# A change to a kernel

A Trainium2 kernel in raw Bass. Each change is traced through the code before it is run; then its result is given, and at the end why.

## The inputs

From the reference program:

~~~python
kernel_name = 'mk_seq_postln_d1_jaxref_r8_22b9d2'
_drawn_inputs = setup_inputs
def setup_inputs(seed: int=0):
    np.random.seed(seed)
    _w = jnp.asarray
    def _L0_attn_setup():
        import jax, jax.numpy as jnp
        import numpy as np
        B, S, E, H = (8, 128, 128, 16)
        EPS = 0.001
        key = jax.random.key(seed)
        ks = jax.random.split(key, 5)
        x = jax.random.normal(ks[0], (B, S, E), dtype=jnp.float32)
        Wq = jax.random.normal(ks[1], (E, E), dtype=jnp.float32) * 0.02
        Wk = jax.random.normal(ks[2], (E, E), dtype=jnp.float32) * 0.02
        Wv = jax.random.normal(ks[3], (E, E), dtype=jnp.float32) * 0.02
        rel_table = jax.random.normal(ks[4], (2 * S - 1, H), dtype=jnp.float32) * 0.02
        gamma = jnp.ones((E,), dtype=jnp.float32)
        beta = jnp.zeros((E,), dtype=jnp.float32)
        return {'x': x, 'Wq': Wq, 'Wk': Wk, 'Wv': Wv, 'rel_table': rel_table, 'gamma': gamma, 'beta': beta}
    _L0_attn_in = _L0_attn_setup()
    def _L0_ffn_setup():
        import jax, jax.numpy as jnp
        import numpy as np
        TOP_K = 4
        key = jax.random.key(seed)
        ks = jax.random.split(key, 5)
        B, T, D = (2, 128, 128)
        P, PD = (32, 32)
        return {'x': jax.random.normal(ks[0], (B, T, D), dtype=jnp.float32), 'hasher_w': jax.random.normal(ks[1], (PD, D), dtype=jnp.float32) * 0.03, 'keys': jax.random.normal(ks[2], (P, PD), dtype=jnp.float32) * 0.1, 'values_down': jax.random.normal(ks[3], (P, D, PD), dtype=jnp.float32) * 0.01, 'values_up': jax.random.normal(ks[4], (P, PD, D), dtype=jnp.float32) * 0.01, 'scale': jnp.full((1,), 0.1, dtype=jnp.float32)}
    _L0_ffn_in = _L0_ffn_setup()
    _d = {'L0_attn_x': _L0_attn_in['x'], 'L0_attn_Wq': _L0_attn_in['Wq'], 'L0_attn_Wk': _L0_attn_in['Wk'], 'L0_attn_Wv': _L0_attn_in['Wv'], 'L0_attn_rel_table': _L0_attn_in['rel_table'], 'L0_attn_gamma': _L0_attn_in['gamma'], 'L0_attn_beta': _L0_attn_in['beta'], 'L0_ffn_hasher_w': _L0_ffn_in['hasher_w'], 'L0_ffn_keys': _L0_ffn_in['keys'], 'L0_ffn_values_down': _L0_ffn_in['values_down'], 'L0_ffn_values_up': _L0_ffn_in['values_up'], 'L0_ffn_scale': _L0_ffn_in['scale']}
    _x0 = _d['L0_attn_x']
    _d['L0_attn_x'] = jax.random.normal(jax.random.fold_in(jax.random.key(seed), 1), (4, 512, 128), dtype=_x0.dtype)
    del _x0
    return _d
def setup_inputs(seed=0):
    import zlib
    import numpy as np
    out = dict(_drawn_inputs(seed))
    spreads = {'L0_attn_gamma': (1.0, 0.2), 'L0_attn_beta': (0.0, 0.1)}
    factors = {'L0_attn_Wq': 8.0,
     'L0_attn_Wk': 8.0,
     'L0_ffn_hasher_w': 42.005,
     'L0_ffn_keys': 41.407,
     'L0_ffn_values_down': 44.173,
     'L0_ffn_values_up': 40.714}
    for name, (base, spread) in spreads.items():
        noise = np.random.default_rng([zlib.crc32(name.encode()), seed]).standard_normal(out[name].shape)
        drawn = base * np.exp(spread * noise) if base else spread * noise
        out[name] = jnp.asarray(drawn.astype(out[name].dtype))
    for name, factor in factors.items():
        out[name] = (out[name] * factor).astype(out[name].dtype)
    return out
~~~

## The kernel

This version passes the check below. Parts that the changes do not touch are left out, as marked.

~~~python
import concourse.bass as bass
from concourse import mybir
from contextlib import ExitStack
def bass_postln_attention_product_key_ffn(nc, x, w_q, w_k, w_v, rel_table, gamma, beta,
                                          hasher_w, keys, values_down, values_up, ffn_scale, out):
    F32, BF16 = mybir.dt.float32, mybir.dt.bfloat16
    ALU, ACT, AX = mybir.AluOpType, mybir.ActivationFunctionType, mybir.AxisListType
    B, S, E = x.shape
    H = rel_table.shape[1]
    D = E // H
    P = 128
    C = S // P
# ... lines 13 to 15 left out
    NE, PD = keys.shape
    NJ = P // PD
    FJ = NE // NJ
# ... lines 19 to 23 left out
    SCORE_SCALE = float(E) ** -0.5
    LEAD = 7
    EARLY = (LEAD - 1) * C
    HPB = S // H
    LAST = rel_table.shape[0] - 1
    NWIN = S
    TILE = 32
    EPS_ATTENTION, EPS_LN = 1e-3, 1e-5
    FILLER, MARK = -3.0e38, 3.0e38
    def constant_from(h):
        return min(max(-(-(LAST - S + HPB + HPB * h) // HPB), 0), H)
    CG = sum(constant_from((g + 1) * J - 1) == 0 for g in range(G))
    assert B % 2 == 0 and CG == G - 2
    assert all(S - 1 - HPB * g * J + (C - 1) * P // H + HPB * constant_from((g + 1) * J - 1) < NWIN
               for g in range(CG, G)) and NWIN - P >= LAST and constant_from(H - 1) < H
    ctx = ExitStack()
    with ctx:
        def sb(name, shape, dt=F32):
            return ctx.enter_context(nc.sbuf_tensor(name, shape, dt))
# ... lines 43 to 46 left out
        ident, ident_bf = sb("ident", [P, P]), sb("ident_bf", [P, P], BF16)
        minus_half = sb("minus_half", [P, C])
        wq_sb, wk_sb, wv_sb = sb("wq_sb", [P, E]), sb("wk_sb", [P, E]), sb("wv_sb", [P, E])
        gamma_sb, beta_sb = sb("gamma_sb", [P, E]), sb("beta_sb", [P, E])
        hasher_sb, keys_sb, keys_t = sb("hasher_sb", [PD, E]), sb("keys_sb", [NE, PD]), sb("keys_t", [PD, NE])
        sim_w = sb("sim_w", [P, NE])
        down_sb = sb("down_sb", [P, NE, PD])
        up_sb = sb("up_sb", [P, FJ, E])
# ... lines 55 to 57 left out
        x_sb = sb("x_sb", [P, B, C, E])
        x_t = sb("x_t", [P, 2, S])
        parts = sb("parts", [P, B, 2, PARTS, S], BF16)
        resid = sb("resid", [P, 2, 2, S])
        v_all = sb("v_all", [P, C, H, B, D])
        v_cur = sb("v_cur", [P, C, H, TILE])
        q_stack, k_stack = sb("q_stack", [P, H, S], BF16), sb("k_stack", [P, H, S], BF16)
# ... lines 65 to 68 left out
        probs = sb("probs", [P, 2, J, S])
        o_sb = sb("o_sb", [P, S])
        rsum = sb("rsum", [P, C, J, 2])
        attn = sb("attn", [P, C, E])
        bias_t = sb("bias_t", [P, 2, S])
        bias_v = sb("bias_v", [P, C, H, B, D])
        z = sb("z", [P, C, E])
        stats, mv = sb("stats", [P, C, 6]), sb("mv", [P, C, 2])
# ... lines 77 to 83 stand in the diff
        wsum, winv = sb("wsum", [P, C]), sb("winv", [P, C])
        w_tok, w_res = sb("w_tok", [P, C, NE]), sb("w_res", [P, C, NE])
        w_parts, w_t = sb("w_parts", [P, C, PARTS, NE], BF16), sb("w_t", [PARTS * NE, S], BF16)
        spread = sb("spread", [PARTS * NE, FJ, NJ, PD], BF16)
        w_rows = sb("w_rows", [P, FJ, S])
        tanh_sb = sb("tanh_sb", [P, 3, S])
        hid = sb("hid", [P, FJ, S])
        y, y_out = sb("y", [P, C, E]), sb("y_out", [P, C, E])
        st_ps = pb("st_ps", [P, 3, S])
        sm_ps = pb("sm_ps", [P, 2, S])
        ov_ps = pb("ov_ps", [P, S])
        mi_ps = pb("mi_ps", [P, S])
        si_ps = pb("si_ps", [P, S])
        stack_dram = nc.dram_tensor("stack_dram", [B, 2, H, D * PARTS * PARTS, S], BF16, kind="Internal").ap()
# ... lines 98 to 119 left out
        misc_ready, misc_done, hidden_made = sem("misc_ready"), sem("misc_done"), sem("hidden_made")
        side_ready, side_done = sem("side_ready"), sem("side_done")
        dve_step, pool_step, act_step = sem("dve_step"), sem("pool_step"), sem("act_step")
        spread_made, w_split, w_chain = sem("spread_made"), sem("w_split"), sem("w_chain")
        tail_spread, tail_copied = sem("tail_spread"), sem("tail_copied")
        tail_made, late_step, late_pool = sem("tail_made"), sem("late_step"), sem("late_pool")
        tail_down, tail_normed = sem("tail_down"), sem("tail_normed")
        tail_up, tail_y, half_made = sem("tail_up"), sem("tail_y"), sem("half_made")
        weighed, tail_weighed = sem("weighed"), sem("tail_weighed")
        y_made, y_stored = sem("y_made"), sem("y_stored")
        def maxima_of(t, u, more):
# ... lines 131 to 147 stand in the diff
            return is_misc(n) and n[:4] != "down"
        def is_side(n):
            return n in SIDE
        FIRST, SECOND, EVERY, LAST_ONE, TAIL = ((True, False, True, False), (True, True, True, False), (True,) * 4,
                                                (True, True, False, True), (False, True, False, True))
        KINDS = [FIRST, SECOND] + [EVERY] * (B - 3) + [LAST_ONE, TAIL]
        def here(n, attention, experts, more, late):
            if n in SPREAD and not attention:
                return False
            return (late if n[:2] == "up" else attention if n in OWN else experts) and (more or n != "shift0")
        def jobs_at(kind, u):
            return (SHORT_JOBS if kind == SECOND else TAIL_JOBS if kind == TAIL else JOBS).get(u, ([], []))
        def jobs_of(kind):
            return [n for u in range(U) for half in jobs_at(kind, u) for n in half if here(n, *kind)]
        def job(t, name, counted):
            before = 0 if counted is is_side else 1
            before += sum(counted(n) for kind in KINDS[:t] for n in jobs_of(kind))
            if t == B + 1:
                return before + 1
            names = jobs_of(KINDS[t])
            return before + sum(counted(n) for n in names[:names.index(name) + 1])
        def shift_job(t, g, counted):
            if g:
                return job(t, f"shift{g}", counted)
            return 1 if is0(t) else job(t - 1, "shift0", counted)
        FIRST_HALF, SECOND_HALF = range(C // 2), range(C // 2, C)
# ... lines 174 to 176 left out
        def hidden_count(f, j):
            return f * FJ + (TAIL_DOWN.index(j) if f == B - 1 else j) + 1
# ... lines 179 to 182 left out
        def tail_y_bank(c, width=S // 2):
            first = c % 2 * P
            return (si_ps[:, first:first + width] if c < C // 2 else st_ps[:, 0, first:first + width])
        def tail_bank(j):
            return [ov_ps[:, :], mi_ps[:, :], sm_ps[:, 0, :], sm_ps[:, 1, :]][j % 4]
        def score_bank(k):
            return 1 if k == U * J - 1 else k % 3
        def scores_since(k):
            return next(n for n in range(1, 5) if score_bank((k - n) % (U * J)) == score_bank(k))
        DVE_STEPS = ["astats", "amv", "bstats", "bmv", "top", "taken", "marked", "wexp", "wsum", "winv", "w"]
        LATE_STEPS = ["cstats", "cmv"]
        POOL_STEPS = ["bias", "aeps", "acentre", "apow", "ascale", "gamma", "resid", "beps", "bcentre", "bpow",
                      "bscale", "sdiff"]
        LATE_POOL = ["ceps", "ccentre", "cpow"]
        ACT_STEPS = ["tanh0", "tanh1", "sexp"] + [f"tanh{j}" for j in range(2, FJ)]
        def dve_at(f, name):
            names = LATE_STEPS if name in LATE_STEPS else DVE_STEPS
            return f * len(names) + (names.index(name) + 1)
        POOL_TAIL, LATE_POOL_TAIL = ["aeps", "apow", "beps", "bpow", "sdiff"], ["ceps", "cpow"]
        def pool_at(f, name):
            if name in LATE_POOL:
                if f < B - 2:
                    return f * len(LATE_POOL) + (LATE_POOL.index(name) + 1)
                return (B - 2) * len(LATE_POOL) + (f - (B - 2)) * len(LATE_POOL_TAIL) + (LATE_POOL_TAIL.index(name) + 1)
            return f * len(POOL_STEPS) + ((POOL_TAIL if f == B - 1 else POOL_STEPS).index(name) + 1)
        ACT_TAIL = ["tanh0", "sexp"] + [f"tanh{j}" for j in TAIL_DOWN[1:]]
        def act_at(f, name):
            return f * len(ACT_STEPS) + ((ACT_TAIL if f == B - 1 else ACT_STEPS).index(name) + 1)
        def prep_banks(b):
            return [(st_ps[:, 0, :], st_ps[:, 1, :], st_ps[:, 2, :]), (ov_ps[:, :], mi_ps[:, :], si_ps[:, :])][b % 2]
# ... lines 213 to 223 left out
        def half_of(rows, half):
            return rows[half * (S // 2):(half + 1) * (S // 2)].rearrange("(c p) e -> p c e", p=P)
        block = ctx.enter_context(nc.Block())
        @block.sync
        def _(sp):
# ... lines 229 to 236 left out
            def load_shift(t, g):
                sp.wait_ge(misc_done, shift_job(t, g, is_kept))
# ... lines 239 to 246 left out
            sp.dma_start(beta_sb[:], bass.AP(beta.tensor, 0, [[0, P], [1, E]])).then_inc(beta_loaded, 16)
# ... lines 248 to 272 left out
            sp.dma_start(gamma_sb[:], bass.AP(gamma.tensor, 0, [[0, P], [1, E]])).then_inc(rows_loaded, 16)
# ... lines 274 to 276 left out
            sp.dma_start(up_sb[:], values_up.rearrange("(j n) p d -> (n p) j d", j=FJ)).then_inc(experts_loaded, 16)
            def round_(t, attention, experts, more, late):
                if attention:
                    if not is0(t):
                        load_slice(t, G - 1)
                    load_shift(t, 1)
                    for b in [1] if t == 0 else range(2, B) if t == 1 else []:
                        sp.wait_ge(parts_written[b], 2 * PARTS * 16)
                    if more:
                        load_slice(t + 1, 0)
# ... lines 287 to 298 stand in the diff
                if attention and more:
                    load_slice(t + 1, 2)
                    load_shift(t + 1, 0)
            def store(f):
                sp.wait_ge(y_made, f + 1)
                apart(sp)
                sp.dma_start(out[f].rearrange("(c p) e -> p c e", p=P), y_out[:]).then_inc(y_stored, 16)
            rounds(sp, round_)
            store(B - 2)
# ... lines 308 to 312 left out
        def _(pool):
            def split_shift(t, g):
                n, m = t * G + g, neg_max[:, g % 2, :]
                pool.wait_ge(max_ready, n * (J * C) + J * C)
                if not (is0(t) and g == 0):
                    pool.wait_ge(misc_ready, shift_job(t, g - 1, is_misc) if g else shift_job(t - 1, G - 1, is_misc))
# ... lines 319 to 334 left out
            def norm(f, k, eps, dst, src, centre=True):
                made, done = (late_step, late_pool) if k == "c" else (dve_step, pool_step)
                m, v, scale = (late_mv, late_veps, late_rstd) if k == "c" else (mv, veps, rstd)
                pool.wait_ge(made, dve_at(f, k + "mv"))
                apart(pool)
                nc.gpsimd.tensor_scalar(v[:], m[:, :, 1], eps, None, ALU.add).then_inc(done, 1)
                if centre:
                    nc.gpsimd.tensor_tensor(dst, src, m[:, :, 0:1].to_broadcast([P, C, E]), ALU.subtract) \
                        .then_inc(done, 1)
                pool.wait_ge(done, pool_at(f, k + "eps"))
                nc.gpsimd.tensor_tensor(scale[:], v[:], minus_half[:], ALU.pow).then_inc(done, 1)
                if centre:
                    pool.wait_ge(done, pool_at(f, k + "pow"))
                    return nc.gpsimd.tensor_tensor(dst, dst, scale[:].unsqueeze(2).to_broadcast([P, C, E]), ALU.mult)
            def weigh(f, t, j):
                pool.wait_ge(hidden_made, hidden_count(f, j))
                if t < B:
                    pool.wait_ge(side_done, job(t, f"w{j}", is_side))
# ... lines 353 to 355 left out
            def split_weights(f):
                pool.wait_ge(dve_step, dve_at(f, "w"))
                if f:
                    pool.wait_ge(side_ready, job(f, "wt", is_side))
# ... lines 360 to 372 left out
            nc.gpsimd.memset(ident[:], 0.0).then_inc(consts_made, 1)
            pool.wait_ge(consts_made, 1)
            nc.gpsimd.affine_select(out=ident[:], in_=ident[:], compare_op=ALU.not_equal, fill=1.0, base=0,
# ... lines 376 to 382 left out
            nc.gpsimd.memset(sim[:, :, NE:], FILLER)
# ... lines 384 to 386 left out
            nc.gpsimd.tensor_copy(ident_bf[:], ident[:]).then_inc(consts_made, 1)
# ... lines 388 to 394 left out
            for b in range(B):
                pool.wait_ge(prep_mm, 4 * b + 1)
                nc.gpsimd.tensor_tensor(x_sb[:, b], x_sb[:, b], beta_sb[:].unsqueeze(1).to_broadcast([P, C, E]),
# ... lines 398 to 407 left out
            for i in range(PARTS):
                rows = slice(i * NE, (i + 1) * NE)
# ... lines 410 to 412 left out
                nc.gpsimd.tensor_copy(spread[rows], ident[rows, rows].rearrange("r (j n) -> r j n", j=FJ).unsqueeze(3)
                                      .to_broadcast([NE, FJ, NJ, PD])).then_inc(spread_made, 1)
            pool.wait_ge(spread_made, PARTS)
            def round_(t, attention, experts, more, late):
                f = t - 1
                if attention and not is0(t):
                    fetch_values(t, G - 1)
                if experts and attention:
                    pool.wait_ge(misc_done, job(t, f"o{PAIRS - 1}", is_kept))
                    nc.gpsimd.tensor_tensor(z[:].rearrange("p c (h d) -> p c h d", d=D),
                                            attn[:].rearrange("p c (h d) -> p c h d", d=D),
                                            bias_v[:, :, :, f, :], ALU.add).then_inc(pool_step, 1)
                if attention:
                    split_shift(t, 1)
                if experts:
                    norm(f, "a", EPS_ATTENTION, z[:], z[:]).then_inc(pool_step, 1)
                    pool.wait_ge(pool_step, pool_at(f, "ascale"))
                    nc.gpsimd.tensor_tensor(z[:], z[:], gamma_sb[:].unsqueeze(1).to_broadcast([P, C, E]),
# ... lines 431 to 443 stand in the diff
                    pool.wait_ge(dve_step, dve_at(f, "top"))
                    nc.gpsimd.tensor_tensor(sdiff[:], sim[:, :, 0:NE], top[:, :, 0:1].to_broadcast([P, C, NE]),
                                            ALU.subtract).then_inc(pool_step, 1)
                if attention:
                    if more:
                        fetch_values(t + 1, 1)
# ... lines 450 to 455 stand in the diff
                    if more:
                        fetch_values(t + 1, 2)
                        split_shift(t + 1, 0)
                    if experts:
                        for j in range(FJ // 2, FJ):
                            weigh(f, t, j)
            def late_norm(f):
                pool.wait_ge(y_stored, f * 16 + 1)
                norm(f, "c", EPS_LN, y_out[:], y[:]).then_inc(y_made, 1)
            rounds(pool, round_)
            f = B - 1
            norm(f, "a", EPS_ATTENTION, None, None, centre=False)
            norm(f, "b", EPS_LN, None, None, centre=False)
            norm(f - 1, "c", EPS_LN, None, None, centre=False)
            pool.wait_ge(dve_step, dve_at(f, "top"))
            nc.gpsimd.tensor_tensor(sdiff[:], sim[:, :, 0:NE], top[:, :, 0:1].to_broadcast([P, C, NE]),
                                    ALU.subtract).then_inc(pool_step, 1)
# ... lines 473 to 475 left out
            norm(f, "c", EPS_LN, None, None, centre=False)
            pool.wait_ge(late_pool, pool_at(f, "cpow"))
            pool.wait_ge(y_stored, f * 16 + 1)
            for c in SECOND_HALF:
# ... lines 480 to 483 left out
        def _(act):
            def copy(dst, src, scale=1.0):
                return nc.scalar.activation(dst, src, ACT.Copy, scale=scale)
            def middle_parts(b):
                for a in range(2):
                    act.wait_ge(*((last_resid, a + 1) if b == B - 1 else (resid_made, 2 * b + a + 1)))
                    copy(parts[:, b, a, 1, :], resid[:, b % 2, a]).then_inc(mid_made if b else first_mid, 1)
            for b in range(B):
                turned, q_made, k_made = prep_banks(b)
                act.wait_ge(prep_mm, 4 * b + 1)
                copy(x_t[:, b % 2, :], turned).then_inc(prep_copied, 1)
                if b >= 2:
                    middle_parts(b - 1)
                for a, made in enumerate((q_made, k_made)):
                    act.wait_ge(prep_mm, 4 * b + 2 + a)
                    copy(parts[:, b, a, 0, :], made).then_inc(prep_copied, 1)
                    if b == B - 1:
                        act.wait_ge(low_made, split_count(b - 2, a))
                        copy(resid[:, 1, a], made).then_inc(last_copied, 1)
# ... lines 503 to 505 left out
                copy(v_all[:, :, :, b, :].rearrange("p c h d -> p (c h) d"),
                     turned.rearrange("p (n d) -> p n d", d=D)).then_inc(prep_copied, 1)
            act.wait_ge(table_mm, 1)
            copy(rel_t[:], st_ps[:, 0, :]).then_inc(table_copied, 1)
            act.wait_ge(table_mm, 2)
            copy(keys_t[:], st_ps[0:PD, 1, 0:NE]).then_inc(table_copied, 1)
            act.wait_ge(table_mm, 3)
            copy(sim_w[:], st_ps[:, 2, 0:NE]).then_inc(table_copied, 1)
            middle_parts(B - 1)
            def bias_copy(g):
# ... lines 516 to 521 left out
                copy(turned[:, 0:n, :], made)
                copy(turned[:, n:, :], made[:, n - 1:n, :].to_broadcast([P, H - n, HPB])).then_inc(bias_copied, 1)
            def bias_keep(g):
                act.wait_ge(bias_turned, g - CG + 1)
                copy(bias_v[:, :, g * J:(g + 1) * J].rearrange("p c j b d -> p c (j b d)"),
                     bias_banks(g)[1].rearrange("p (c n) -> p c n", c=C)).then_inc(bias_kept, 1)
            def bias_spread():
                act.wait_ge(bias_mm, 1)
                n = CG * J * B * D
                copy(bias_v[:, :, 0:CG * J].rearrange("p c h b d -> p c (h b d)"),
                     st_ps[:, 2, 0:n].unsqueeze(1).to_broadcast([P, C, n])).then_inc(bias_kept, 1)
            def shift_copy(t, g):
                act.wait_ge(misc_ready, shift_job(t, g, is_misc))
                if not (is0(t) and g == 0):
                    act.wait_ge(shift_loaded[(g - 1) % G], 16 * (t if g == 0 else t + 1))
                copy(shift_rows[:, :], mi_bf[0:PARTS * J * C, 0:P]).then_inc(misc_done, 1)
            mi_bf, si_bf = mi_ps[:, :].bitcast(BF16), si_ps[:, :].bitcast(BF16)
# ... lines 539 to 547 left out
            copy(half_scale[:], scale_sb[:], 0.5).then_inc(table_copied, 1)
# ... lines 549 to 554 left out
                                     scale=SCORE_SCALE).then_inc(probs_ready, 1)
            def o_copy(t, n, in_round):
                act.wait_ge(pv_done, t * U + 2 * C * (n + 1))
                if not (is0(t) and n == 0):
                    name = f"o{(n - 1) % PAIRS}"
                    act.wait_ge(*((side_ready, job(in_round, name, is_side)) if is_side(name) else
                                  (misc_ready, job(in_round, name, is_misc))))
                copy(o_sb[:], ov_ps[:]).then_inc(o_copied, 1)
# ... lines 563 to 574 stand in the diff
                    copy(w_t[:], si_bf[0:PARTS * NE, 0:S]).then_inc(side_done, 1)
                elif name in SPREAD:
                    j = int(name[1:])
                    act.wait_ge(side_ready, job(t, name, is_side))
                    if t > 1:
                        act.wait_ge(weighed, hidden_count(f - 1, j))
                    copy(w_rows[:, j], si_ps[:]).then_inc(side_done, 1)
                else:
                    act.wait_ge(misc_ready, job(t, name, is_misc))
                    j = int(name[4:])
                    nc.scalar.activation(tanh_sb[:, j % 3, :], mi_ps[:], ACT.Tanh, scale=0.5).then_inc(act_step, 1)
            def round_(t, attention, experts, more, late):
                def copies(half):
                    for name in half:
                        if name.startswith("shift") and here(name, attention, experts, more, late):
                            shift_copy(*((t, int(name[5:])) if name != "shift0" else (t + 1, 0)))
                        elif name in ("x1t", "sim", "wt") + SPREAD or name.startswith("down"):
                            if here(name, attention, experts, more, late):
                                expert_copy(t, name)
                for u in range(U):
                    before, behind = jobs_at((attention, experts, more, late), u)
                    if attention:
# ... lines 597 to 600 left out
                    if u == 2 * C and attention:
                        o_copy(t, 0, t)
                    copies(before)
                    if u == 8 and experts:
                        act.wait_ge(pool_step, pool_at(t - 1, "sdiff"))
                        nc.scalar.activation(sexp[:], sdiff[:], ACT.Exp).then_inc(act_step, 1)
                    if attention:
# ... lines 608 to 614 left out
            act.wait_ge(side_ready, job(B - 1, "o0", is_side))
            copy(o_sb[:], ov_ps[:]).then_inc(o_copied, 1)
            expert_copy(B, "x1t")
            expert_copy(B, "sim")
            tail_gate(0)
            act.wait_ge(pool_step, pool_at(B - 1, "sdiff"))
            nc.scalar.activation(sexp[:], sdiff[:], ACT.Exp).then_inc(act_step, 1)
# ... lines 622 to 627 left out
            expert_copy(B, "wt")
            tail_gate(6)
            for n, j in enumerate(TAIL_POOL):
                act.wait_ge(tail_spread, j + 1)
                copy(w_rows[:, j], tail_bank(j)).then_inc(tail_copied, 1)
# ... lines 633 to 636 left out
        def _(dve):
# ... lines 638 to 662 left out
            def attend(t, n, in_round):
                name = f"o{n}"
                if is_side(name):
                    dve.wait_ge(side_ready, job(in_round, name, is_side))
                else:
                    dve.wait_ge(misc_ready, job(in_round, name, is_misc))
                bank, done = (si_ps, side_done) if is_side(name) else (mi_ps, misc_done)
                o = bank[:].rearrange("p (c j k w) -> p c j k w", c=C, j=J, k=2)
# ... lines 671 to 678 left out
            def add_bias(f, part):
                heads = slice(part.start // D, part.stop // D)
                dve.wait_ge(side_done if part.start == 0 else misc_done,
                            job(f, "o0", is_side) if part.start == 0 else job(f + 1, f"o{PAIRS - 1}", is_kept))
                nc.vector.tensor_tensor(z[:, :, part].rearrange("p c (h d) -> p c h d", d=D),
                                        attn[:, :, part].rearrange("p c (h d) -> p c h d", d=D),
                                        bias_v[:, :, heads, f, :], ALU.add).then_inc(tail_made, 1)
            def norm_buffers(k):
                return (late_stats, late_mv, late_step) if k == "c" else (stats, mv, dve_step)
# ... lines 688 to 704 left out
            def flat(a):
                return a[:].rearrange("p c n -> p (c n)")
            def hidden(t, j):
                dve.wait_ge(act_step, act_at(t - 1, f"tanh{j}"))
                nc.vector.scalar_tensor_tensor(out=hid[:, j], in0=tanh_sb[:, j % 3, :], scalar=1.0, in1=mi_ps[:],
                                               op0=ALU.add, op1=ALU.mult).then_inc(hidden_made, 1)
            def find_top(f):
                for c in range(C):
                    i = nc.vector.max(top[:, c, :], sim[:, c, 0:NE])
# ... lines 714 to 716 left out
            def mark(f, chunks):
                after(f, "taken")
                for c in chunks:
                    i = nc.vector.match_replace(marked[:, c, :], taken[:, c, :], sim[:, c, :], MARK)
                if c == C - 1:
                    step(i)
            def weights_of_marked(f):
                after(f, "marked")
                dve.wait_ge(act_step, act_at(f, "sexp"))
                step(nc.vector.scalar_tensor_tensor(out=wexp[:], in0=marked[:, :, 0:NE], scalar=MARK, in1=sexp[:],
# ... lines 727 to 729 left out
            def share(f):
# ... lines 731 to 733 left out
                step(nc.vector.scalar_tensor_tensor(out=w_tok[:], in0=wexp[:], scalar=half_scale[:, 0:1],
                                                    in1=winv[:].unsqueeze(2).to_broadcast([P, C, NE]),
                                                    op0=ALU.mult, op1=ALU.mult))
            def expert_steps(t, u, s, attention, late):
                f = t - 1
                at = (u, s)
                if at == (1, 0):
                    attend(f, PAIRS - 1, t)
                elif at == (1, 3):
                    dve.wait_ge(pool_step, pool_at(f, "bias"))
                    stats_of(f, "a", z, FIRST_HALF)
                elif at == (2, 0):
# ... lines 746 to 775 stand in the diff
                stats_of(f, "c", y, chunks)
            def round_(t, attention, experts, more, late):
                for u in range(U):
                    maxima = maxima_of(t, u, more) if attention else []
# ... lines 780 to 795 stand in the diff
            rounds(dve, round_)
            def weigh(j):
                dve.wait_ge(hidden_made, hidden_count(B - 1, j))
                dve.wait_ge(tail_spread, j + 1)
                nc.vector.tensor_tensor(hid[:, j], hid[:, j], tail_bank(j), ALU.mult).then_inc(tail_weighed, 1)
            def tail_hidden(j):
                dve.wait_ge(act_step, act_at(B - 1, f"tanh{j}"))
                nc.vector.scalar_tensor_tensor(out=hid[:, j], in0=tail_tanh(j), scalar=1.0, in1=tail_down_bank(j),
# ... lines 804 to 806 left out
            add_bias(f, slice(E // 2, E))
# ... lines 808 to 811 left out
            for c in range(C):
                i = nc.vector.scalar_tensor_tensor(out=z[:, c, :], in0=z[:, c, :], scalar=mv[:, c, 0:1], in1=gamma_sb[:],
# ... lines 814 to 816 left out
            dve.wait_ge(pool_step, pool_at(f, "apow"))
            for c in range(C):
                i = nc.vector.scalar_tensor_tensor(out=z[:, c, :], in0=z[:, c, :], scalar=rstd[:, c:c + 1],
                                                   in1=x_sb[:, f, c, :], op0=ALU.mult, op1=ALU.add)
            i.then_inc(tail_made, 1)
            dve.wait_ge(tail_made, 4)
            stats_of(f, "b", z)
            mv_of(f, "b")
            late_y(f - 1, B)
# ... lines 826 to 835 stand in the diff
            share(f)
            tail_hidden(0)
            tail_hidden(1)
            tail_hidden(2)
            tail_hidden(3)
            tail_hidden(7)
            tail_hidden(4)
            weigh(0)
# ... lines 844 to 850 left out
            dve.wait_ge(late_pool, pool_at(f - 1, "cpow"))
            dve.wait_ge(y_stored, (f - 1) * 16 + 1)
            for c in range(C):
                i = nc.vector.tensor_scalar(y_out[:, c, :], y[:, c, :], late_mv[:, c, 0:1], late_rstd[:, c:c + 1],
                                            ALU.subtract, ALU.mult)
            i.then_inc(y_made, 1)
            dve.wait_ge(y_made, B - 1)
            for half, chunks in enumerate((FIRST_HALF, SECOND_HALF)):
# ... lines 859 to 865 stand in the diff
                    i = nc.vector.bn_stats(late_stats[:, c, :], y[:, c, :])
                i.then_inc(tail_y, 1)
                dve.wait_ge(tail_y, 2 * half + 2)
                for c in chunks:
                    i = nc.vector.bn_aggr(late_mv[:, c, :], late_stats[:, c, :])
            i.then_inc(late_step, 2)
            dve.wait_ge(late_pool, pool_at(f, "cpow"))
            dve.wait_ge(y_stored, f * 16 + 1)
            for c in FIRST_HALF:
# ... lines 875 to 878 left out
        def _(pe):
            mi_bf, si_bf = mi_ps[:, :].bitcast(BF16), si_ps[:, :].bitcast(BF16)
            pitch = rel_t[:, :].ap[0][0]
            def prep(b):
# ... lines 883 to 889 left out
                for c in range(C):
                    i = nc.tensor.transpose(turned[:, c * P:(c + 1) * P], x_sb[:, b, c, :], ident[:])
# ... lines 892 to 942 left out
            def turn(dst, src, idn):
                return nc.tensor.transpose(dst, src, idn)
            def up(f, j, in_round):
                if j == 0:
                    count = job(in_round, f"up{FJ - 1}", is_side) - 1
                    if count > 0:
                        pe.wait_ge(side_done, count)
                pe.wait_ge(weighed, hidden_count(f, j))
                for c in range(C):
                    i = nc.tensor.matmul(si_ps[:, c * P:(c + 1) * P], hid[:, j, c * P:(c + 1) * P], up_sb[:, j, :],
                                         start=(j == 0 and c == 0), stop=(j == FJ - 1), skip_group_check=True)
                if j == FJ - 1:
                    i.then_inc(side_ready, 1)
            def tail_up_part(j, c):
                return nc.tensor.matmul(tail_y_bank(c, P), hid[:, j, c * P:(c + 1) * P], up_sb[:, j, :],
                                        start=(j == 0 and c % 2 == 0), stop=(j == FJ - 1), skip_group_check=True)
            def tail_up_ready(j):
                if j in TAIL_VECTOR:
                    pe.wait_ge(tail_weighed, TAIL_VECTOR.index(j) + 1)
                else:
                    pe.wait_ge(weighed, (B - 1) * FJ + TAIL_POOL.index(j) + 1)
# ... lines 964 to 967 left out
            def misc(t, name, kind):
                f = t - 1
                if name.startswith("up"):
                    up(t - 2, int(name[2:]), t)
                    return
                bank, ready = (si_ps, side_ready) if is_side(name) else (mi_ps, misc_ready)
                if is_side(name):
                    count = job(t, name, is_side) - 1
                    if count > 0:
                        pe.wait_ge(side_done, count)
                else:
                    count = job(t, name, is_kept)
                    pe.wait_ge(misc_done, count - 1 if is_kept(name) else count)
                    names = [n for n in jobs_of(kind) if is_misc(n)]
# ... lines 982 to 984 left out
                if name.startswith("o"):
                    n = int(name[1:])
                    pe.wait_ge(o_copied, (f if n == PAIRS - 1 else t) * PAIRS + n + 1)
                    for c in range(C):
                        i = turn(bank[:, c * P:(c + 1) * P], o_sb[:, c * P:(c + 1) * P], ident[:])
                elif name.startswith("shift"):
                    g = int(name[5:])
                    pe.wait_ge(shift_split, (t + 1 if g == 0 else t) * G + g + 1)
                    i = turn(mi_bf[:, 0:P], shift_parts[:].rearrange("p i n -> p (i n)"), ident_bf[:])
                elif name == "x1t":
                    if t < B:
                        pe.wait_ge(pool_step, pool_at(f, "bscale"))
# ... lines 997 to 1005 stand in the diff
                elif name == "wt":
                    pe.wait_ge(w_split, f + 1)
                    pe.wait_ge(spread_made, PARTS)
                    for c in range(C):
                        i = turn(si_bf[0:PARTS * NE, c * P:(c + 1) * P], w_parts[:, c].rearrange("p i n -> p (i n)"),
                                 ident_bf[:])
                elif name in SPREAD:
                    pe.wait_ge(side_done, job(t, "wt", is_side))
                    i = spread_weights(bank[:, :], int(name[1:]))
                else:
# ... lines 1016 to 1018 left out
                    i = nc.tensor.matmul(mi_ps[:], down_sb[:, j * NJ:(j + 1) * NJ, :], x1_t[:],
                                         start=True, stop=True)
                i.then_inc(ready, 1)
            def spread_weights(bank, j):
                return nc.tensor.matmul(bank, spread[:, j].rearrange("r n p -> r (n p)"), w_t[:], start=True, stop=True)
# ... lines 1024 to 1034 left out
            for n in range(NWIN // P):
                i = turn(st_ps[:, 0, n * P:(n + 1) * P], rel_win[:, n, :], ident[:])
# ... lines 1037 to 1039 left out
            turn(st_ps[0:PD, 1, 0:NE], keys_sb[:], ident[0:NE, 0:NE]).then_inc(table_mm, 1)
            early_maxima(1)
            pe.wait_ge(table_copied, 2)
            nc.tensor.matmul(st_ps[:, 2, 0:NE], hasher_sb[:], keys_t[:], start=True, stop=True).then_inc(table_mm, 1)
# ... lines 1044 to 1050 left out
            def bias_turn(g):
                pe.wait_ge(bias_copied, g - CG + 1)
                pe.wait_ge(bias_kept, g - CG + 1) if g == CG else pe.wait_ge(bias_copied, 2)
                for c in range(C):
                    i = turn(bias_banks(g)[1][:, c * P:(c + 1) * P], bias_t[:, g % 2, c * P:(c + 1) * P], ident[:])
                i.then_inc(bias_turned, 1)
            for g in range(CG, G):
# ... lines 1058 to 1060 left out
                for kc in range(C):
                    for j in range(J):
                        h = g * J + j
                        window = bass.AP(rel_t, S - 1 - HPB * h + (P // H) * kc, [[pitch, P], [HPB, n], [-1, HPB]])
# ... lines 1065 to 1069 left out
                if g == CG:
# ... lines 1071 to 1074 left out
                    turn(mi_bf[:, 0:P], shift_parts[:].rearrange("p i n -> p (i n)"), ident_bf[:]) \
                        .then_inc(misc_ready, 1)
# ... lines 1077 to 1082 left out
            def round_(t, attention, experts, more, late):
                kind = (attention, experts, more, late)
# ... lines 1085 to 1088 left out
                for u in range(U):
                    before, behind = jobs_at(kind, u)
                    todo = maxima_of(t, u, more) if attention else []
# ... lines 1092 to 1094 left out
                    def score(*heads):
                        for j in heads:
                            if attention:
                                scores(t, u, j)
                    spread = not any(here(n, *kind) and n[:2] in ("do", "up") for n in jobs_at(kind, u - 1)[1])
# ... lines 1100 to 1103 left out
                    if u and attention:
                        values(t, u - 1)
                    elif u == 0 and experts:
# ... lines 1107 to 1113 left out
            def keep_running(bank, n):
                for _ in range(n):
                    nc.tensor.matmul(bank, ident_bf[:], k_stack[:, 0, :], start=True, stop=True)
            def tail_spreading(j):
                spread_weights(tail_bank(j), j).then_inc(tail_spread, 1)
            def tail_first_layer(j):
                nc.tensor.matmul(tail_down_bank(j), down_sb[:, j * NJ:(j + 1) * NJ, :], x1_t[:],
# ... lines 1121 to 1123 left out
            pe.wait_ge(hidden_made, hidden_count(f - 1, FJ - 1))
            pe.wait_ge(o_copied, B * PAIRS)
            for c in range(C):
                i = turn(mi_ps[:, c * P:(c + 1) * P], o_sb[:, c * P:(c + 1) * P], ident[:])
            i.then_inc(misc_ready, 1)
            for j in range(FJ):
                up(f - 1, j, B)
            keep_running(st_ps[:, 0, :], 8)
            misc(B, "x1t", TAIL)
            keep_running(st_ps[:, 0, :], 3)
            misc(B, "sim", TAIL)
# ... lines 1135 to 1144 left out
            misc(B, "wt", TAIL)
            pe.wait_ge(hidden_made, hidden_count(f, 2))
            tail_first_layer(6)
            pe.wait_ge(side_done, job(B, "wt", is_side))
# ... lines 1149 to 1164 left out
            for j in range(FJ - CHUNKED, FJ):
                tail_up_ready(j)
            for chunks in (FIRST_HALF, SECOND_HALF):
                for j in range(FJ - CHUNKED, FJ):
# ... lines 1169 to 1188 left out
~~~

## The check

Each version is built for the chip and then run in the instruction-level simulator with its race detector on. The run must end, and the outputs must be finite and agree with the reference within bounds. A version can fail by a data race, a semaphore race, a deadlock, NaN or inf, wrong values, a read of memory that it has not written, or a refusal by the build. The simulator fills memory that was never written with NaN and refuses most reads of bytes that still belong to an earlier tile. The race detector takes semaphore waits and drains, with what follows from them, as order. Queue order serves between TensorE's matmuls and transposes, except in the row-tile case below; on another engine it does not order a compute instruction's write after an earlier compute instruction's read, whatever the distance. It also counts as data races, when nothing orders them, two engines on one PSUM bank and 32-partition quadrant, reads included; two matmuls from different row tiles of one tiling mode into one bank and quadrant; and two Pool instructions in which different Q7 cores both read or both write the same 16 partitions, the cores being counted from each operand's start partition. A wait on an engine's compute instruction covers its earlier compute instructions. Most reads of SBUF or PSUM bytes last written under another tensor's name are refused, padding included.

## Change 1, to the kernel above

~~~diff
--- before.py
+++ after.py
@@ -77,7 +77,7 @@
         late_stats, late_mv = sb("late_stats", [P, C, 6]), sb("late_mv", [P, C, 2])
         late_veps, late_rstd = sb("late_veps", [P, C]), sb("late_rstd", [P, C])
         veps, rstd = sb("veps", [P, C]), sb("rstd", [P, C])
-        x1, x1_t = sb("x1", [P, C, E]), sb("x1_t", [P, S])
+        x1, x1_t = sb("x1", [P, 2, C, E]), sb("x1_t", [P, S])
         sim, top, taken = sb("sim", [P, C, NE + 8 - TOPK]), sb("top", [P, C, 8]), sb("taken", [P, C, 8])
         sdiff, sexp = sb("sdiff", [P, C, NE]), sb("sexp", [P, C, NE])
         marked, wexp = sb("marked", [P, C, NE + 8 - TOPK]), sb("wexp", [P, C, NE])
@@ -131,17 +131,19 @@
             if t == 0 and u < C:
                 return [divmod(k, C) for k in range(EARLY + u * (C + 1), EARLY + (u + 1) * (C + 1))]
             return [(u + LEAD, c) for c in range(C) if more or u + LEAD < U]
-        JOBS = {0: (["up0", "up1"], ["o1"]), 1: (["up2", "up3"], []), 2: (["shift1", "up4"], ["up5"]),
-                3: (["up6"], ["up7"]), 4: ([], []), 5: ([], ["x1t"]),
-                6: (["shift2", "sim"], ["down0"]), 7: ([], ["down1"]), 8: ([], ["o0", "down2"]),
-                9: (["shift3"], ["down3"]), 10: ([], ["wt", "down4"]), 11: (["w0"], ["down5", "w1"]),
-                12: (["w2"], ["down6", "w3"]), 13: (["w4"], ["down7", "w5"]), 14: (["shift0", "w6"], []),
-                15: ([], ["w7"])}
-        SHORT_JOBS = {**JOBS, 5: ([], []), 6: (["x1t", "shift2"], ["sim", "down0"])}
+        JOBS = {0: (["up0"], ["o1"]), 1: (["up1"], []), 2: (["shift1"], ["up2"]), 3: (["up3"], []), 4: (["up4"], []),
+                5: (["up5"], ["x1t"]), 6: (["shift2", "up6"], ["sim"]), 7: (["up7"], ["down0"]), 8: ([], ["down1"]),
+                9: (["shift3"], ["down2"]), 10: (["o0"], ["down3"]), 11: (["wt"], ["down4"]), 12: (["w0"], ["down5", "w1"]),
+                13: (["w2"], ["down6", "w3"]), 14: (["shift0", "w4"], ["down7", "w5"]), 15: (["w6"], ["w7"])}
+        SHORT_JOBS = {**JOBS, 5: ([], []), 6: (["x1t", "shift2"], ["sim"])}
         TAIL_JOBS = {0: (["o1"], [f"up{j}" for j in range(FJ)]), 5: ([], ["x1t"]), 6: (["sim"], []), 11: ([], ["wt"])}
         OWN = ("shift0", "shift1", "shift2", "shift3", "o0")
         SPREAD = tuple(f"w{j}" for j in range(FJ))
-        SIDE = ("x1t", "sim", "o0", "wt", f"up{FJ - 1}") + SPREAD
+        SIDE = ("o0", "wt", f"up{FJ - 1}") + SPREAD
+        STATS_B, TOP, LATE_Y = (4, 0), (7, 1), (9, 2)
+        def after_at(at, n=1):
+            k = at[0] * C + at[1] + n
+            return k // C, k % C
         def is_misc(n):
             return n[:2] != "up" and n not in SIDE
         def is_kept(n):
@@ -287,12 +289,12 @@
                     load_shift(t, 2)
                     if is0(t):
                         write_parts(2, slice(0, H), parts_written[2])
-                if late:
-                    store(t - 2)
                 if attention and more:
                     load_slice(t + 1, 1)
                 if attention:
                     load_shift(t, 3)
+                if late:
+                    store(t - 2)
                 if is0(t):
                     for b in range(3, B):
                         write_parts(b, slice(0, H), parts_written[b])
@@ -431,13 +433,9 @@
                                             ALU.mult).then_inc(pool_step, 1)
                     pool.wait_ge(pool_step, pool_at(f, "gamma"))
                     nc.gpsimd.tensor_tensor(z[:], z[:], x_sb[:, f], ALU.add).then_inc(pool_step, 1)
-                    if late:
-                        pool.wait_ge(side_done, job(t, f"up{FJ - 1}", is_side))
-                    norm(f, "b", EPS_LN, x1[:], z[:]).then_inc(pool_step, 1)
+                    norm(f, "b", EPS_LN, x1[:, f % 2], z[:]).then_inc(pool_step, 1)
                 if attention:
                     split_shift(t, 2)
-                    if late:
-                        late_norm(t - 2)
                     if more:
                         fetch_values(t + 1, 0)
                 if experts:
@@ -450,6 +448,8 @@
                     split_shift(t, 3)
                 if experts:
                     split_weights(f)
+                    if late:
+                        late_norm(t - 2)
                     for j in range(FJ // 2):
                         weigh(f, t, j)
                 if attention:
@@ -563,12 +563,12 @@
             def expert_copy(t, name):
                 f = t - 1
                 if name == "x1t":
-                    act.wait_ge(side_ready, job(t, name, is_side))
-                    copy(x1_t[:], si_ps[:]).then_inc(side_done, 1)
+                    act.wait_ge(misc_ready, job(t, name, is_misc))
+                    copy(x1_t[:], mi_ps[:]).then_inc(misc_done, 1)
                     return
                 if name == "sim":
-                    act.wait_ge(side_ready, job(t, name, is_side))
-                    copy(sim[:, :, 0:NE], si_ps[:, 0:C * NE].rearrange("p (c n) -> p c n", c=C)).then_inc(side_done, 1)
+                    act.wait_ge(misc_ready, job(t, name, is_misc))
+                    copy(sim[:, :, 0:NE], mi_ps[:, 0:C * NE].rearrange("p (c n) -> p c n", c=C)).then_inc(misc_done, 1)
                     return
                 if name == "wt":
                     act.wait_ge(side_ready, job(t, name, is_side))
@@ -746,30 +746,32 @@
                     stats_of(f, "a", z, SECOND_HALF)
                 elif at == (2, 1):
                     mv_of(f, "a")
-                elif at == ((3, 1) if late else (4, 2)):
+                elif at == (STATS_B if late else (4, 2)):
                     dve.wait_ge(pool_step, pool_at(f, "resid"))
                     stats_of(f, "b", z, FIRST_HALF)
-                elif at == ((3, 2) if late else (4, 3)):
+                elif at == (after_at(STATS_B) if late else (4, 3)):
                     stats_of(f, "b", z, SECOND_HALF)
-                elif at == ((3, 3) if late else (5, 0)):
+                elif at == (after_at(STATS_B, 2) if late else (5, 0)):
                     mv_of(f, "b")
-                elif at == ((6, 3) if late else (7, 0)):
-                    dve.wait_ge(side_done, job(t, "sim", is_side))
+                elif at == TOP:
+                    dve.wait_ge(misc_done, job(t, "sim", is_kept))
                     apart(dve)
                     find_top(f)
-                elif at == (7, 1):
+                elif at == after_at(TOP):
                     mark(f, FIRST_HALF)
-                elif at == (7, 2):
+                elif at == after_at(TOP, 2):
                     mark(f, SECOND_HALF)
-                elif at == (8, 2):
+                elif at == (8, 3):
                     weights_of_marked(f)
-                elif at == (8, 3):
+                elif at == (9, 1):
                     share(f)
+                if s == 0 and 8 <= u < 8 + FJ:
+                    hidden(t, u - 8)
                 if s == 0 and 7 <= u < 7 + FJ:
                     hidden(t, u - 7)
             def late_y(f, in_round):
                 dve.wait_ge(side_ready, job(in_round, f"up{FJ - 1}", is_side))
-                nc.vector.scalar_tensor_tensor(out=flat(y), in0=flat(x1), scalar=2.0, in1=si_ps[:],
+                nc.vector.scalar_tensor_tensor(out=flat(y), in0=x1[:, f % 2].rearrange("p c e -> p (c e)"), scalar=2.0, in1=si_ps[:],
                                                op0=ALU.mult, op1=ALU.add).then_inc(side_done, 1)
             def late_stats_of(f, in_round, chunks=range(C)):
                 dve.wait_ge(side_done, job(in_round, f"up{FJ - 1}", is_side))
@@ -780,16 +782,18 @@
                     for s in range(C):
                         for pos_c in maxima[s:s + 1] if s < C - 1 else maxima[s:]:
                             maximum(t, *pos_c)
-                        if attention and (u, s) == (10, 1):
+                        if attention and (u, s) == (11, 1):
                             attend(t, 0, t)
                             if not more:
                                 add_bias(t, slice(0, E // 2))
                         if late and attention:
-                            if (u, s) == (4, 0):
+                            if (u, s) == LATE_Y:
                                 late_y(t - 2, t)
-                            elif (u, s) in ((4, 1), (4, 2)):
-                                late_stats_of(t - 2, t, FIRST_HALF if s == 1 else SECOND_HALF)
-                            elif (u, s) == (4, 3):
+                            elif (u, s) == after_at(LATE_Y):
+                                late_stats_of(t - 2, t, FIRST_HALF)
+                            elif (u, s) == after_at(LATE_Y, 2):
+                                late_stats_of(t - 2, t, SECOND_HALF)
+                            elif (u, s) == after_at(LATE_Y, 3):
                                 mv_of(t - 2, "c")
                         if experts:
                             expert_steps(t, u, s, attention, late)
@@ -826,10 +830,10 @@
             late_stats_of(f - 1, B)
             dve.wait_ge(pool_step, pool_at(f, "bpow"))
             for c in range(C):
-                nc.vector.tensor_scalar(x1[:, c, :], z[:, c, :], mv[:, c, 0:1], rstd[:, c:c + 1],
+                nc.vector.tensor_scalar(x1[:, f % 2, c, :], z[:, c, :], mv[:, c, 0:1], rstd[:, c:c + 1],
                                         ALU.subtract, ALU.mult).then_inc(tail_normed, 1)
             mv_of(f - 1, "c")
-            dve.wait_ge(side_done, job(B, "sim", is_side))
+            dve.wait_ge(misc_done, job(B, "sim", is_kept))
             find_top(f)
             mark(f, range(C))
             weights_of_marked(f)
@@ -859,7 +863,7 @@
                 dve.wait_ge(tail_up, half + 1)
                 part = slice(half * (C // 2), (half + 1) * (C // 2))
                 nc.vector.scalar_tensor_tensor(out=y[:, part].rearrange("p c e -> p (c e)"),
-                                               in0=x1[:, part].rearrange("p c e -> p (c e)"), scalar=2.0,
+                                               in0=x1[:, f % 2, part].rearrange("p c e -> p (c e)"), scalar=2.0,
                                                in1=tail_y_bank(part.start), op0=ALU.mult, op1=ALU.add).then_inc(tail_y, 1)
                 dve.wait_ge(tail_y, 2 * half + 1)
                 for c in chunks:
@@ -997,9 +1001,9 @@
                     for c in range(C):
                         if t == B:
                             pe.wait_ge(tail_normed, c + 1)
-                        i = turn(bank[:, c * P:(c + 1) * P], x1[:, c, :], ident[:])
+                        i = turn(bank[:, c * P:(c + 1) * P], x1[:, f % 2, c, :], ident[:])
                 elif name == "sim":
-                    pe.wait_ge(side_done, job(t, "x1t", is_side))
+                    pe.wait_ge(misc_done, job(t, "x1t", is_kept))
                     for c in range(C):
                         i = nc.tensor.matmul(bank[:, c * NE:(c + 1) * NE], x1_t[:, c * P:(c + 1) * P], sim_w[:],
                                              start=True, stop=True)
~~~

### Trace

1. Hunks in order.
 - `x1` grows to `[P, 2, C, E]`, adding 2 KiB per partition.
 - `JOBS` and `SHORT_JOBS` are re-timed. "x1t" and "sim" leave `SIDE`, so they move from `si_ps` to `mi_ps` and from `side_*` to `misc_*`. `STATS_B`, `TOP`, `LATE_Y` and `after_at` are added.
 - SP: `store(t - 2)` moves behind `load_shift(t, 3)`.
 - Pool: the wait on `up7` before norm "b" goes. The norm writes `x1[:, f % 2]`. `late_norm` moves behind `split_weights`.
 - ACT: the x1t and sim copies read `mi_ps`.
 - DVE: step positions move, a second `hidden` line appears, `late_y` reads `x1[:, f % 2]`, and `attend(t, 0)` moves to (11, 1).
 - Tail: `x1` is indexed by f, and the sim wait is on `misc_done`.
 - PE: x1t transposes `x1[:, f % 2]`; sim waits `misc_done`.

2. Sizes: S=512, P=128, C=4, NE=PD=32, so NJ=4, FJ=8. H=16 heads, B=4. The job tables give U=16 units. Rounds: t=0 FIRST, t=1 SECOND, t=2 EVERY, t=3 LAST_ONE, then the tail.

3. `x1` double buffering. Does norm "b" of f overwrite rows that `late_y(f-1)` still needs? f=1 writes slot 1 and `late_y(0)` reads slot 0. At f=2, slot 0 is rewritten in round 3; `late_y(0)` ran in round 2 at (9, 2). DVE later in round 2 increments `dve_step` for "w" of f=1 at (10, ...) or (9, 1). If share is at (9, 1), it precedes (9, 2) and does not cover it, but the round-3 "amv" step, on which norm "a" waits, comes after `late_y` on DVE. So `pool.wait_ge(made, dve_at(f, k + "mv"))` closes it.

4. Bank move of x1t and sim. x1t reaches `mi_ps` through `misc`, whose wait is `count - 1` of `misc_done` for kept jobs. `is_kept` excludes only names beginning "down". ACT increments `misc_done` for x1t and sim, and "sim" waits `job(t, "x1t", is_kept)`. Counts follow `jobs_of`, derived from the same tables. down0 follows sim on the misc sequence and waits its copy. In the tail, the order o1, x1t, sim is also the order of `TAIL_JOBS`. These agree.

5. `store` and `late_norm`. `store(0)` waits `y_made`, which Pool gives after `split_weights`, in turn after DVE "w" at (9, 1) and "cmv" at (9, 2)+3 = (10, 1). Could SP's `load_shift(t, 3)` before it need the store? It needs shift3 at u=9, which needs none of it. `load_slice(t + 1, 2)` comes after the store, late in the round, and Pool's `split_shift(t, 3)` precedes `late_norm`. No cycle is visible.

6. ACT step order. `ACT_STEPS` stays `["tanh0", "tanh1", "sexp"]`, but down0 is now behind unit 7 and down1 behind unit 8, while sexp remains at `if u == 8 and experts` right after `copies(before)`. The behind copies come later, so the real order is tanh0, sexp, tanh1. For f=0, `act_at(0, "tanh1")` = 2 is met by sexp, and `act_at(0, "sexp")` = 3 is met by tanh1. Is that covered? `weights_of_marked` at (8, 3) waits for 3, so a `hidden(t, 1)` at (9, 0) would be covered by it. A `hidden(t, 1)` at (8, 0) would not.

7. Which positions does `hidden` take? The new text has both lines:
 `if s == 0 and 8 <= u < 8 + FJ: hidden(t, u - 8)` and, unremoved, `if s == 0 and 7 <= u < 7 + FJ: hidden(t, u - 7)`.
 Neither is an `elif`. First trip, u=7: hidden(0). u=8: hidden(0), then hidden(1). Middle, u=11: hidden(3), hidden(4). Last, u=15: hidden(7). Every layer but the order's ends is therefore computed twice: 16 increments of `hidden_made` per round, against `hidden_count(f, j)`, which assumes 8.

8. First trip in round t=1, u=7, s=0. DVE runs `maximum` for one chunk, position (14, 0), from `maxima_of` with LEAD=7. Then `hidden(1, 0)` waits `act_step >= act_at(0, "tanh0")` = 1. Who supplies it? ACT's tanh of "down0", whose matmul PE issues as the behind job of unit 7. Previously down0 was behind unit 6, a unit earlier than this wait.

9. Can PE reach the end of unit 7? Its `todo` for u=7 is the same four chunks, (14, 0) to (14, 3). The maxima have `sm_ps`, two banks (`[P, 2, S]`); the other six PSUM banks are st (3), ov, mi and si. After DVE frees chunk 0, PE can fill chunks 1 and 2; chunk 3 needs the bank of chunk 1, which DVE takes only at s=1, after `hidden(1, 0)`. If chunk 3 is issued ahead of the behind jobs, the circle is closed: DVE waits for tanh0, ACT for down0, PE for DVE. The PE lines between 1092 and 1113 that fix this order are left out; the printed part places the `todo` list and scores before `values(t, u - 1)`, and `spread` looks at the behind jobs of `u - 1` as work that ended the previous unit. That supports the circle without printing its last line.

10. If PE did issue down0 earlier, what follows? At (8, 0), hidden(0) is repeated after the first one raised `hidden_made` to 1, the count releasing `mi_ps` for down1. The repeat reads `mi_ps` while PE may write down1, and hidden(1) waits for 2, met by sexp, while ACT may still write `tanh_sb[:, 1]`. Nothing orders either pair. Pool's `weigh` would also read `hid` by counts that run ahead. So that branch ends in a data race.

11. Weighing: the leftover `hidden(t, u - 7)` is certain to be wrong. It is met first as a wait at (7, 0) of round 1 on work queued behind unit 7, and two maxima banks cannot carry PE past four chunks. A hang is the most likely first failure; the race of step 10 is the alternative if the unseen PE order lets down0 out. The forecast is a deadlock.

Verdict before the run: it deadlocks (chance of passing: 3 in 100).

### Result

The version deadlocked.

~~~text
DeadlockException: Deadlock detected!
simulate(): machine quiescent with 11 timeline(s) still parked — deadlock:
  Core 0: DVE waits for ACT, ACT waits for PE, PE waits for DVE.
  Core 0: DVE is stuck at I-1907 (TensorScalarPtr, kernel.py:709): act_step (Sem161) is 0 and must be >= 1. ACT I-1038 (Activation, kernel.py:585) would add 1, but ACT is stuck at it; 35 more instructions would add to it.
  Core 0: ACT is stuck at I-1038 (Activation, kernel.py:585): misc_ready (Sem154) is 10 and must be >= 11. PE I-3324 (Matmult, kernel.py:1023) would add 1, but comes 2 instructions after I-3321, where PE is stuck; 41 more instructions would add to it.
  Core 0: PE is stuck at I-3321 (Matmult, kernel.py:920): max_ready (Sem147) is 121 and must be >= 122. DVE I-1909 (TensorReduce, kernel.py:659) would add 1, but comes 1 instruction after I-1907, where DVE is stuck; 134 more instructions would add to it.
  Core 0: PL is stuck at I-391 (TensorTensor, kernel.py:443): dve_step (Sem159) is 4 and must be >= 5. DVE I-1915 (Max, kernel.py:713) wou
~~~

## Trying a fix

Steps 7 and 9 found it: the old `hidden(t, u - 7)` line makes DVE await `act_step` 1 before its next maximum, holding PE at `max_ready` 122 and ACT at `misc_ready` 11. The slip step 6 found, `sexp` now preceding `tanh1`, is mended in `ACT_STEPS` too.

~~~diff
--- before.py
+++ after.py
@@ -197,5 +197,5 @@
                       "bscale", "sdiff"]
         LATE_POOL = ["ceps", "ccentre", "cpow"]
-        ACT_STEPS = ["tanh0", "tanh1", "sexp"] + [f"tanh{j}" for j in range(2, FJ)]
+        ACT_STEPS = ["tanh0", "sexp"] + [f"tanh{j}" for j in range(1, FJ)]
         def dve_at(f, name):
             names = LATE_STEPS if name in LATE_STEPS else DVE_STEPS
@@ -768,6 +768,4 @@
                 if s == 0 and 8 <= u < 8 + FJ:
                     hidden(t, u - 8)
-                if s == 0 and 7 <= u < 7 + FJ:
-                    hidden(t, u - 7)
             def late_y(f, in_round):
                 dve.wait_ge(side_ready, job(in_round, f"up{FJ - 1}", is_side))
~~~

Layer j is queued behind unit 7 + j, and the one remaining call consumes it at unit 8 + j, so all eight are computed once by (15, 0). The list keeps its length, so round offsets stand. The main risk was hidden by the first fault: "wt" is now a before job of unit 11, while `attend(t, 0)` frees its bank only at (11, 1). Left-out PE order decides that; a pass remains likely. Chance of passing: 84 in 100.

The patched version passed the check.

The run confirms that the repair breaks the cycle and that the "wt" risk of the forecast, a guess at left-out PE order, did not arise; the patched version was not run on a chip. It cures the fault and keeps the whole re-timing. The `ACT_STEPS` hunk was not tested alone: with the old list, the wait for 3 at (8, 3) already stood before `hidden(t, 1)` at (9, 0), so its need is not proven.

## Why change 1 failed

The deciding rule comes from the message: each engine waits on an instruction that stands at, or is queued behind, another's unmet wait. Before the change the `u - 7` line was safe because "down0" was queued behind unit 6, whose maxima DVE takes before (7, 0). A chip would hang too: the Trainium skill's page on debugging hangs names an unsatisfiable set of semaphore waits as a usual cause.

The trace in hindsight. Steps 7 to 9 decided it and reached the real cause. Step 7 errs in "Every layer but the order's ends is therefore computed twice": u=7 to 14 and u=8 to 15 each cover j=0 to 7, so all eight are, as its own 16 says. Step 3's "later in round 2" is wrong for "w": `share` is at (9, 1), ahead of `late_y` at (9, 2), and its "amv" order is what holds. Step 4 errs in "excludes only names beginning "down"": `is_kept` also demands `is_misc(n)`, which drops the up and `SIDE` names. Step 9 rested on left-out PE lines; the message, with PE stuck ahead of the matmul that ACT needs, settles the order. Step 10's race branch, which leans on the left-out waits in `misc`, was not run; the patched version has no repeated call. Step 6's order mismatch is gone there: `ACT_STEPS` now begins tanh0, sexp, tanh1.

To carry over. When a producer's job moves a unit later in a software-pipelined schedule, check that each consumer's old call was removed, and that no engine waits on it ahead of an increment that the issuing engine needs before it can reach that job.
